# A change to a kernel

A Trainium2 kernel in raw Bass. Each change is traced through the code before it is run; then its result is given, and at the end why.

## The inputs

The reference program's inputs, by name, type and shape:

~~~text
x: float32 [16, 512, 128]
adj: float32 [512, 512]
L0_gnn_alpha_train: float32 [512]
L0_gnn_w: float32 [128, 128]
L0_gnn_d: float32 [128]
L0_gnn_fc_in_w: float32 [128, 128]
L0_gnn_fc_in_b: float32 [128]
L1_gnn_W1: float32 [128, 128]
L1_gnn_b1: float32 [128]
L1_gnn_W2: float32 [128, 128]
L1_gnn_b2: float32 [128]
~~~

## The kernel

This version passes the check below. Parts that the changes do not touch are left out, as marked.

~~~python
import numpy as np
import concourse.bass as bass
from concourse import mybir
from contextlib import ExitStack
F32 = mybir.dt.float32
ALU = mybir.AluOpType
ACT = mybir.ActivationFunctionType
AX = mybir.AxisListType
P = 128
N = 512
T = N // P
D = 128
B = 16
C = B * D
STEPS = 8
DT = 1.0 / STEPS
LEAF = 16
LEVELS = [32, 64, 128, 256, 512]
EPS = 2.0 ** -24
LN_EPS = 1e-5
TINY = 1e-34
BIG = 1024.0
CHUNKS = 24
SWEEPS = 4
SMALLEST = 1e-17
CHAIN = 8
WINDOW = P // 4
UNROLL = 4
NEWTON = 9
INV = 7
def shape_constants():
# ... lines 32 to 36 left out
    for s in range(INV):
        w = 1 << s
        sib[:, s] = (p[:, None] // (2 * w) == q[None] // (2 * w)) & (p[:, None] // w != q[None] // w)
    return {
        "c_ident": np.concatenate([np.eye(P), np.eye(P)[:, :1]], 1),
        "c_below": (k > c + 1).reshape(P, T * N),
# ... lines 43 to 55 left out
class Chain:
    def __init__(self, eng, sem):
        self.eng, self.sem, self.n = eng, sem, 0
    def __call__(self, ins):
        self.post(ins)
        self.sync()
    def post(self, ins):
        ins.then_inc(self.sem, 1)
        self.n += 1
    def sync(self):
        self.eng.wait_ge(self.sem, self.n)
    def mark(self, ins):
        self.post(ins)
        return self.n
    def wait(self, number):
        self.eng.wait_ge(self.sem, number)
    def restart(self):
        self.sync()
        self.eng.sem_clear(self.sem)
        self.n = 0
def take(eng, sem):
    eng.wait_ge(sem, 1)
    eng.sem_clear(sem)
def wide(ap, n):
    return ap.unsqueeze(2).broadcast_to([ap.shape[0], ap.shape[1], n])
def eig_gnn(nc, x, adj, alpha, w, d, fcw, fcb, W1, b1, W2, b2, consts, out, stop=99):
    ctx = ExitStack()
    with ctx:
        def sb(name, shape):
            return ctx.enter_context(nc.sbuf_tensor(name, shape, F32))
        def sem(name):
            return ctx.enter_context(nc.semaphore(name))
        ps = [ctx.enter_context(nc.psum_tensor(f"ps{i}", [P, N], F32)) for i in range(8)]
# ... lines 89 to 97 left out
        before = sb("before", [P, T, N])
# ... lines 99 to 101 left out
        h = sb("h", [P, T, C])
        hT = sb("hT", [P, B * N])
        al4 = sb("al4", [P, T])
        dcol = sb("dcol", [P, 1])
# ... lines 106 to 117 left out
        A = sb("A", [P, T, N])
        AsT = sb("AsT", [P, T, N])
        U = sb("U", [P, T, N])
# ... lines 121 to 123 left out
        drow = sb("drow", [P, N])
        erow = sb("erow", [P, N + 2])
        am = sb("am", [P, N + 8])
        qrow = sb("qrow", [P, N])
        small = sb("small", [P, 64])
        NL = N // LEAF
# ... lines 130 to 133 left out
        qs = sb("qs", [NL, 72])
        qspace = hT[0:NL, 0:2 * P * T]
        qraw = qspace[:, 0:2 * LEAF + 2].rearrange("p (a b) -> p a b", b=2)
        qfb = qspace[:, 64:66 + 2 * LEAF].rearrange("p (a b) -> p a b", b=2)
# ... lines 138 to 146 left out
        lamq = sb("lamq", [NL, LEAF])
        Vt = sb("Vt", [P, T, N])
        lam = sb("lam", [P, T])
        junk = sb("junk", [P, N])
# ... lines 151 to 166 left out
        s_dr = sem("s_dr")
        s_col = sem("s_col")
        s_p = sem("s_p")
        s_row = sem("s_row")
        s_am = sem("s_am")
        s_xn = sem("s_xn")
        s_n2 = sem("s_n2")
        s_nrm = sem("s_nrm")
        s_au = sem("s_au")
        s_tv = sem("s_tv")
        s_tri = sem("s_tri")
        s_q = sem("s_q")
        s_q1 = sem("s_q1")
        s_q1r = sem("s_q1r")
        s_q2 = sem("s_q2")
        s_q2r = sem("s_q2r")
        s_qr = sem("s_qr")
        s_qrr = sem("s_qrr")
        s_left = sem("s_left")
        s_leftp = sem("s_leftp")
        s_mored = sem("s_mored")
        s_morea = sem("s_morea")
        s_moreg = sem("s_moreg")
        s_morep = sem("s_morep")
        s_rot = sem("s_rot")
        s_rotd = sem("s_rotd")
        s_z = sem("s_z")
        s_vz = sem("s_vz")
        s_leaf = sem("s_leaf")
        s_v = sem("s_v")
        s_m = sem("s_m")
        s_as = sem("s_as")
        s_at2 = sem("s_at2")
        s_zdone = sem("s_zdone")
        s_ast = sem("s_ast")
        s_exp = sem("s_exp")
        s_wt = sem("s_wt")
# ... lines 204 to 265 left out
        split = ctx.enter_context(nc.sbuf_tensor("split", [P, 4, 2 * T], BF16))
        blocks = sb("blocks", [P, 6, N // LEVELS[0]])
        rows = [hT[:, i * 540:i * 540 + N + 2] for i in range(15)]
        perm16 = h[:, 1, 0:T * N // 2].bitcast(BF16).rearrange("p (t n) -> p t n", t=T)
        inv = h[:, 0, :].rearrange("p (t n) -> p t n", t=T)
# ... lines 271 to 274 left out
        NPART = 3
# ... lines 276 to 283 left out
        def windows(b):
            wl = max(b, P)
            return [(w, wl, range(w // P, (w + wl) // P)) for w in range(0, N, wl)]
        def window(b, j):
            wl = max(b, P)
            w0 = j * P // wl * wl
            return slice(w0, w0 + wl)
        def while_leaves_left(eng, more, ready, sweep, after=None):
            left = eng.alloc_register("leaves_left")
            eng.wait_ge(ready, 1)
            eng.sem_clear(ready)
            with eng.Fori(0, CHUNKS):
                eng.reg_load(left, more[0:1, 0:1].bitcast(mybir.dt.int32))
                with eng.If_ne(left, 0):
                    with eng.Fori(0, SWEEPS):
                        sweep()
                    if after:
                        after()
                    take(eng, ready)
        XN, AL, N2, NRM, NZ, SG, BETA, DLT, NDL, H2, R2, S, NKAP, NR2, INZ, RN = (small[:, i:i + 1] for i in range(16))
        KAP, AL2, SGZ, ALZ = (small[:, i:i + 1] for i in (24, 25, 26, 27))
        pc2, nextcol, ecol, again = (c4[:, i, :] for i in (9, 10, 11, 12))
        ucol, ucol0, pcol, qc, qc2, uc2, acol, xcol, anext = (c4[:, i, :] for i in (0, 1, 2, 3, 4, 5, 6, 7, 8))
        @block.sync
        def _(sp):
            sp.dma_start(m1[:, :, :], adj.rearrange("(j p) n -> p j n", p=P)).then_inc(ld_adj, 16)
            n = 0
            for dst, name in ((ident[:, :], "c_ident"), (step[:, :], "c_step"), (iota[:, :], "c_iota"),
                              (leafsel[:, :], "c_leaf"), (base4[:, :, :], "c_base"), (own[:, :, :], "c_own"),
                              (sib[:, :, :], "c_sib"), (upper[:, :], "c_upper"), (lower[:, :], "c_lower"),
                              (eye[:, :, :], "c_eye"), (before[:, :, :], "c_before"), (notafter[:, :, :], "c_notafter")):
                src = consts[name]
                if len(dst.shape) == 3:
                    src = src.rearrange("p (a b) -> p a b", a=dst.shape[1])
                sp.dma_start(dst, src).then_inc(ld_c, 16)
            sp.dma_start(al4[:, :], alpha.rearrange("(j p) -> p j", p=P), allow_slow_non_contiguous=True).then_inc(ld_w, 16)
            for dst, src in ((dcol, d), (b1col, b1)):
                sp.dma_start(dst[:, :], src.rearrange("(p o) -> p o", o=1)).then_inc(ld_w, 16)
# ... lines 322 to 331 left out
            if stop <= 2:
                sp.wait_ge(s_tri, 1)
                return
            sp.wait_ge(s_leaf, 1)
            sp.wait_ge(s_vz, 1)
            sp.wait_ge(s_zdone, 1)
            per = P // LEAF
            for b in range(NL):
                p0 = (b % per) * LEAF
                sp.dma_start(Vt[p0:p0 + LEAF, b // per, b * LEAF:(b + 1) * LEAF], Zq[b:b + 1, :, :]).then_inc(s_v, 16)
            for j in range(T):
                sp.dma_start(lam[:, j:j + 1], lamq[j * per:(j + 1) * per, :]).then_inc(s_v, 16)
            if stop <= 3:
                sp.wait_ge(s_v, 16 * (NL + T))
                return
            if stop <= 4:
                sp.wait_ge(s_vn, len(LEVELS))
                return
            for m in range(T):
                sp.wait_ge(s_y, m + 1)
# ... lines 352 to 355 left out
        def _(pe):
# ... lines 357 to 362 left out
                                            start=(j == 0), stop=(j == T - 1))
            last.then_inc(s_cs, 1)
            for m in range(T):
                for j in range(T):
                    last = nc.tensor.transpose(ps[1 + m][:, j * P:(j + 1) * P], m1[:, j, m * P:(m + 1) * P],
                                               ident[:, 0:P])
                last.then_inc(s_at, 1)
            def spread(bank, column, t=0):
                for j in range(t, T):
                    last = nc.tensor.transpose(bank[:, j * P:(j + 1) * P], column[:, j:j + 1].broadcast_to([P, P]),
                                               ident[:, 0:P])
                return last
            def spread_column(t):
                take(pe, s_col)
                spread(ps[0], acol, t).then_inc(s_row, 1)
            def spread_product(t):
                take(pe, s_p)
                spread(ps[1], pcol, t).then_inc(s_au, 1)
            pe.wait_ge(s_dg, 1)
            spread(ps[0], c4[:, 10, :]).then_inc(s_dr, 1)
            pe.wait_ge(s_as, 1)
            pe.wait_ge(s_adjfree, 2)
            for m in range(T):
                for j in range(T):
                    last = nc.tensor.transpose(ps[1 + m][:, j * P:(j + 1) * P], m3[:, j, m * P:(m + 1) * P],
                                               ident[:, 0:P])
            last.then_inc(s_ast, 1)
            pe.wait_ge(ld_w, 16 * 9)
            nc.tensor.transpose(ps[6][:, 0:P], wmat[:, :], ident[:, 0:P])
            nc.tensor.transpose(ps[6][:, P:2 * P], fcw_s[:, :], ident[:, 0:P]).then_inc(s_wt, 1)
            pe.wait_ge(s_wt2, 1)
            nc.tensor.matmul(ps[7][:, 0:P], wTd[:, :], wT[:, :], start=True, stop=True).then_inc(s_we, 1)
            pe.wait_ge(ld_x, 16 * T)
            pe.wait_ge(s_at2, 1)
            for b in range(B):
                if b >= 4:
                    pe.wait_ge(s_xe0, b - 3)
# ... lines 400 to 405 left out
            for n in range(B):
# ... lines 407 to 409 left out
                for i in range(4):
                    b = grp * 4 + i
                    last = nc.tensor.matmul(ps[2 + n % 4][:, i * D:(i + 1) * D],
                                            hT[:, b * N + j * P:b * N + (j + 1) * P], fcwT[:, :],
                                            start=True, stop=True)
                last.then_inc(s_h0, 1)
# ... lines 416 to 423 left out
            pe.wait_ge(s_xe0, 2 * B)
            def euler(grp, piece):
                m, i = piece // 4, piece % 4
                if piece == 0:
                    take(pe, s_eh)
                cols = slice(grp * N, (grp + 1) * N)
                nc.tensor.matmul(ps[2 + m][:, :], AsT[:, i, m * P:(m + 1) * P], h[:, i, cols],
                                 start=(i == 0), stop=False)
                at = (grp * 4 + i) * N + m * P
                last = nc.tensor.matmul(ps[2 + m][:, i * D:(i + 1) * D], hT[:, at:at + P], Wp[:, :],
                                        start=False, stop=False)
                if i == 3:
                    last = nc.tensor.matmul(ps[2 + m][:, :], dtI[:, :], xs[:, m, cols], start=False, stop=True)
                if piece == 15:
                    last.then_inc(s_mb, 1)
                b = ((grp - 1) % 4) * 4 + piece // 4
                if piece % 4 == 0:
                    take(pe, s_et)
                bank = ps[6 + (piece // 4) % 2]
                last = nc.tensor.transpose(bank[:, (piece % 4) * P:(piece % 4 + 1) * P],
                                           h[:, piece % 4, b * D:(b + 1) * D], ident[:, 0:P])
                if piece % 4 == 3:
                    last.then_inc(s_tb, 1)
            for t in range(T):
                with pe.Fori(0, 2):
                    for grp in range(4):
                        for piece in range(16):
                            spread_column(t)
                            euler(grp, piece)
                            spread_product(t)
            if stop <= 2:
                return
            def count_left():
                take(pe, s_left)
                nc.tensor.matmul(ps[0][0:1, 0:1], qs[:, 8:9], ones[0:NL, 0:1], start=True, stop=True).then_inc(s_leftp, 1)
            pe_left = pe.alloc_register("leaves_left")
            take(pe, s_morep)
            with pe.Fori(0, CHUNKS):
                pe.reg_load(pe_left, more_p[0:1, 0:1].bitcast(mybir.dt.int32))
                with pe.If_ne(pe_left, 0):
                    count_left()
                    take(pe, s_morep)
            if stop <= 3:
                return
            for li, b in enumerate(LEVELS):
                final = b == N
                pe.wait_ge(s_z1, li + 1)
                if li == 0:
                    pe.wait_ge(s_v, 16 * (NL + T))
                else:
                    pe.wait_ge(s_vn, li)
                spread(ps[0], lam)
                spread(ps[1], lanes[:, 0, :]).then_inc(s_zr, 1)
                pe.wait_ge(s_par, li + 1)
                for w0, wl, js in windows(b):
                    win = slice(w0, w0 + wl)
                    for j in js:
                        nc.tensor.matmul(ps[0][:, win], split[:, 3, j:j + 1].broadcast_to([P, P]), perm16[:, j, win],
                                         start=(j == js[0]), stop=(j == js[-1]))
                    for half in range(2):
                        for part in range(NPART):
                            for j in js:
                                last = nc.tensor.matmul(
                                    ps[2 + half][:, win],
                                    split[:, part, half * T + j:half * T + j + 1].broadcast_to([P, P]),
                                    perm16[:, j, win], start=(part == 0 and j == js[0]),
                                    stop=(part == NPART - 1 and j == js[-1]))
                last.then_inc(s_sr, 1)
                for r in range(T):
                    win = window(b, r)
                    js = range(win.start // P, win.stop // P)
                    for j in js:
                        last = nc.tensor.matmul(ps[4 + r][:, win], Vt[:, j, r * P:(r + 1) * P], m1[:, j, win],
                                                start=(j == js[0]), stop=(j == js[-1]))
                last.then_inc(s_srt, 1)
# ... lines 499 to 514 left out
                for w0, wl, js in windows(b):
                    win = slice(w0, w0 + wl)
                    for j in js:
                        for i in js:
                            lhs, rhs = (m3, A) if final else (A, m3)
                            last = nc.tensor.matmul(ps[j][:, win], lhs[:, i, j * P:(j + 1) * P], rhs[:, i, win],
                                                    start=(i == js[0]), stop=(i == js[-1]))
                last.then_inc(s_vp, 1)
            if stop <= 4:
                return
            pe.wait_ge(s_vn, len(LEVELS))
            for grp in range(T):
# ... lines 527 to 534 left out
            last.then_inc(s_utp, 1)
            with pe.Fori(0, INV):
                take(pe, s_wyb)
                for grp in range(T):
                    o = slice(grp * P, (grp + 1) * P)
                    nc.tensor.matmul(ps[5][:, o], WBt[:, grp, :], WX[:, grp, :], start=True, stop=True)
                    last = nc.tensor.matmul(ps[6][:, o], WB[:, grp, :], WXt[:, grp, :], start=True, stop=True)
                last.then_inc(s_wy1, 1)
                take(pe, s_wye)
                for grp in range(T):
                    o = slice(grp * P, (grp + 1) * P)
                    nc.tensor.matmul(ps[7][:, o], WXt[:, grp, :], WS1[:, grp, :], start=True, stop=True)
                    last = nc.tensor.matmul(ps[4][:, o], WX[:, grp, :], WS2[:, grp, :], start=True, stop=True)
                last.then_inc(s_wy2, 1)
            pe.wait_ge(s_ut, 1)
            pe.wait_ge(s_wyi, 1)
            for n, grp in enumerate(reversed(range(T))):
                if n:
                    pe.wait_ge(s_qv, n)
                for j in range(grp, T):
                    last = nc.tensor.matmul(ps[0][:, :], U[:, j, grp * P:(grp + 1) * P], Vt[:, j, :],
                                            start=(j == grp), stop=(j == T - 1))
                last.then_inc(s_y1, 1)
# ... lines 558 to 565 left out
            for i in range(T):
                for j in range(T):
                    last = nc.tensor.transpose(ps[i][:, j * P:(j + 1) * P], Vt[:, j, i * P:(i + 1) * P], ident[:, 0:P])
            last.then_inc(s_vt, 1)
            pe.wait_ge(s_vte, 1)
            for n in range(B + 2):
                if n < B:
                    if n >= 2:
                        pe.wait_ge(s_age, n - 1)
                    for j in range(T):
                        last = nc.tensor.matmul(ps[n % 2][:, :], xs[:, j, n * D:(n + 1) * D], Vt[:, j, :],
                                                start=(j == 0), stop=(j == T - 1))
                    last.then_inc(s_ag, 1)
# ... lines 579 to 589 left out
                        last = nc.tensor.matmul(ps[4 + n % 2][:, m * D:(m + 1) * D],
                                                hid[n % 2][:, m * P:(m + 1) * P], W2s[:, :], start=True, stop=True)
                    last.then_inc(s_m2, 1)
            pe.wait_ge(s_m2e, B)
            for n in range(T * 4):
                m, grp = n // 4, n % 4
                if n >= 2:
                    pe.wait_ge(s_ree, n - 1)
                for j in range(T):
                    last = nc.tensor.matmul(ps[6 + n % 2][:, :], A[:, j, m * P:(m + 1) * P],
                                            h[:, j, grp * N:(grp + 1) * N], start=(j == 0), stop=(j == T - 1))
                last.then_inc(s_re, 1)
        @block.gpsimd
        def _(pool):
            if stop <= 2:
                return
            z = Chain(pool, s_z)
            ts, tt = nc.gpsimd.tensor_scalar, nc.gpsimd.tensor_tensor
            nc.gpsimd.memset(zt[:, :, :], 0.0).then_inc(s_rotd, 1)
            def sweep():
                take(pool, s_rot)
                for i in range(LEAF - 2, -1, -1):
                    sn, cs = rots[:, i, 0:1], rots[:, i, 1:2]
                    z.post(ts(zt[:, 0:2, :], Zq[:, i:i + 2, :], cs, None, ALU.mult))
                    z(ts(zt[:, 2:4, :], Zq[:, i:i + 2, :], sn, None, ALU.mult))
                    z.post(tt(Zq[:, i + 1, :], zt[:, 1, :], zt[:, 2, :], ALU.add))
                    z(tt(Zq[:, i, :], zt[:, 0, :], zt[:, 3, :], ALU.subtract))
                z.restart()
                nc.gpsimd.tensor_copy(zt[:, 0, 0:1], zt[:, 1, 0:1]).then_inc(s_rotd, 1)
            while_leaves_left(pool, more_g, s_moreg, sweep)
            nc.gpsimd.tensor_copy(zt[:, 2, 0:1], zt[:, 3, 0:1]).then_inc(s_zdone, 1)
        @block.scalar
        def _(act):
            def layernorm_scalar(done):
                for j in range(T):
                    act.wait_ge(s_lnc, done + j + 1)
                    nc.scalar.activation(m1w[:, :], hT[:, j * C:(j + 1) * C] if done else h[:, j, :],
                                         ACT.Square).then_inc(s_lnq, 1)
                    act.wait_ge(s_lnv, done + j + 1)
                    nc.scalar.activation(lnv[:, 1, :], lnv[:, 0, :], ACT.Sqrt).then_inc(s_lns, 1)
            act.wait_ge(s_dsq, 1)
            nc.scalar.activation(c4[:, 9, :], c4[:, 8, :], ACT.Sqrt).then_inc(s_sq, 1)
            def householder(t):
                take(act, s_am)
                nc.scalar.activation(junk_a[:, t * P:N], am[:, t * P:N], ACT.Square, accum_out=XN).then_inc(s_xn, 1)
                take(act, s_n2)
                nc.scalar.activation(NRM, N2, ACT.Sqrt).then_inc(s_nrm, 1)
            act.wait_ge(ld_w, 16 * 9)
            nc.scalar.activation(c4[:, 13, :], al4[:, :], ACT.Exp, scale=-1.0).then_inc(s_exp, 1)
            act.wait_ge(s_ast, 1)
            for m in range(T):
                last = nc.scalar.activation(AsT[:, m, :], ps[1 + m][:, :], ACT.Copy)
            last.then_inc(s_at2, 1)
            for n in range(2 * B):
                b = n % B
                if n == 2 * B - 1:
                    nc.scalar.activation(junk_a[:, 0:1], ones[:, 0:1], ACT.Copy).then_inc(s_et, 1)
                act.wait_ge(s_xt0, n + 1)
                nc.scalar.activation(hT[:, b * N:(b + 1) * N], ps[2 + b % 4][:, :], ACT.Copy).then_inc(s_xe0, 1)
            def store_state(grp, piece):
                if piece % 4 == 3:
                    take(act, s_tb)
                    b = ((grp - 1) % 4) * 4 + piece // 4
                    nc.scalar.activation(hT[:, b * N:(b + 1) * N], ps[6 + (piece // 4) % 2][:, :],
                                         ACT.Copy).then_inc(s_et, 1)
                if piece == 15:
                    take(act, s_mb)
                    for m in range(T):
                        last = nc.scalar.activation(h[:, m, grp * N:(grp + 1) * N], ps[2 + m][:, :], ACT.Copy)
                    last.then_inc(s_eh, 1)
            for t in range(T):
                with act.Fori(0, 2):
                    for grp in range(4):
                        for piece in range(16):
                            householder(t)
                            store_state(grp, piece)
            layernorm_scalar(0)
            if stop <= 2:
                return
            def sweep():
                take(act, s_q1)
                nc.scalar.activation(qs[:, 1:2], qs[:, 0:1], ACT.Sqrt).then_inc(s_q1r, 1)
                for i in range(LEAF - 2, -1, -1):
                    take(act, s_qr)
                    nc.scalar.activation(qr[:, 1, i:i + 1], qr[:, 0, i:i + 1], ACT.Sqrt).then_inc(s_qrr, 1)
                    if i == LEAF - 8:
                        take(act, s_q2)
                        nc.scalar.activation(qs[:, 3:4], qs[:, 2:3], ACT.Sqrt).then_inc(s_q2r, 1)
            while_leaves_left(act, more_a, s_morea, sweep)
            if stop <= 3:
                return
            for li, b in enumerate(LEVELS):
                act.wait_ge(s_zzq, li + 1)
                nc.scalar.activation(rows[9][:, 1:N + 1], rows[4][:, 1:N + 1], ACT.Sqrt).then_inc(s_tau, 1)
                act.wait_ge(s_btp, li + 1)
                for i in range(T):
                    win = window(b, i)
                    last = nc.scalar.activation(m3[:, i, win], ps[i][:, win], ACT.Copy)
                last.then_inc(s_bt, 1)
                act.wait_ge(s_xq, li + 1)
                nc.scalar.activation(lanes[:, 30, :], lanes[:, 29, :], ACT.Sqrt).then_inc(s_xs, 1)
                act.wait_ge(s_xtp, li + 1)
                for i in range(T):
                    win = window(b, i)
                    last = nc.scalar.activation(A[:, i, win], ps[4 + i][:, win], ACT.Copy)
                last.then_inc(s_xt, 1)
                act.wait_ge(s_vp, li + 1)
                for j in range(T):
                    win = window(b, j)
                    last = nc.scalar.activation(Vt[:, j, win], ps[j][:, win], ACT.Copy)
                last.then_inc(s_vn, 1)
            if stop <= 4:
                return
            act.wait_ge(s_utp, 1)
            for grp in range(T):
                last = nc.scalar.activation(m2[:, grp, :], ps[grp][:, :], ACT.Copy)
            last.then_inc(s_ut, 1)
            for n in range(T):
                act.wait_ge(s_y1, n + 1)
                nc.scalar.activation(WX1, ps[0][:, :], ACT.Copy).then_inc(s_y1e, 1)
                act.wait_ge(s_y2, n + 1)
                nc.scalar.activation(WX2, ps[1][:, :], ACT.Copy).then_inc(s_y2e, 1)
            act.wait_ge(s_vt, 1)
            for i in range(T):
                last = nc.scalar.activation(A[:, i, :], ps[i][:, :], ACT.Copy)
            last.then_inc(s_vte, 1)
            for n in range(B):
                act.wait_ge(s_m1, n + 1)
                if n >= 2:
                    act.wait_ge(s_m2, n - 1)
                nc.scalar.activation(hid[n % 2], ps[2 + n % 2][:, :], ACT.Relu, bias=b1col[:, 0:1]).then_inc(s_m1e, 1)
            layernorm_scalar(T)
        @block.vector
        def _(dve):
# ... lines 724 to 795 left out
                                        fcb_r[:, :].unsqueeze(1).broadcast_to([P, 4, D]), ALU.add).then_inc(s_he0, 1)
            nc.vector.tensor_copy(junk[:, 0:1], ones[:, 0:1]).then_inc(s_eh, 1)
            dve.wait_ge(ld_t, 32)
            h_ = Chain(dve, s_tv)
            stt, ts, tt = nc.vector.scalar_tensor_tensor, nc.vector.tensor_scalar, nc.vector.tensor_tensor
            column = lambda tab, t, k: tab[:, t:T, bass.ds(k, 1)].rearrange("p j o -> p (j o)")
            def householder(w0, kk, last=False):
                t = w0 // P
                k = w0 + kk
                nk = k if last else k + 1
                w = slice(w0, N)
                on = slice(t, T)
                busy = T - t > 2
                def product(j):
                    if j < T:
                        h_.post(stt(out=m3[:, j, w], in0=A[:, j, w], scalar=1.0, in1=am[:, w],
                                    op0=ALU.mult, op1=ALU.mult, accum_out=xcol[:, j:j + 1]))
                def update_p(j):
                    if j < T:
                        h_.post(stt(out=A[:, j, w], in0=ps[1][:, w], scalar=uc2[:, j:j + 1], in1=A[:, j, w],
                                    op0=ALU.mult, op1=ALU.add))
                    return h_.n
                take(dve, s_row)
                if not busy:
                    h_.sync()
                    tt(am[:, w], ps[0][:, w], step[:, bass.ds(N - 2 - kk, N - w0)], ALU.mult).then_inc(s_am, 1)
                has_al = h_.mark(nc.vector.tensor_copy(AL, ps[0][:, bass.ds(nk, 1)]))
                u_used = has_al - 1
                h_.post(nc.vector.tensor_copy(drow[:, bass.ds(k, 1)], ps[0][:, bass.ds(k, 1)]))
                if busy:
                    if u_used:
                        h_.wait(u_used)
                    has_x = h_.mark(tt(am[:, w], ps[0][:, w], step[:, bass.ds(N - 2 - kk, N - w0)], ALU.mult))
                h_.post(tt(ucol0[:, on], acol[:, on], column(m1, t, k), ALU.mult))
                h_.wait(has_al)
                has_al2 = h_.mark(ts(AL2, AL, AL, TINY, ALU.mult, ALU.max))
                has_sign = h_.mark(ts(SG, AL, 0.0, 0.5, ALU.is_ge, ALU.subtract))
                h_.post(nc.vector.tensor_copy(nextcol[:, on], column(A, t, nk)))
                if busy:
# ... lines 835 to 837 left out
                    product(t + 1)
                else:
                    h_.post(nc.vector.tensor_copy(ecol[:, on], column(m2, t, k)))
                take(dve, s_xn)
                h_.wait(has_al2)
                tt(N2, AL2, XN, ALU.add).then_inc(s_n2, 1)
                if busy:
                    product(t + 2)
                else:
                    product(t)
                    product(t + 1)
                h_.wait(has_sign)
                h_.post(stt(out=SGZ, in0=XN, scalar=0.0, in1=SG, op0=ALU.is_gt, op1=ALU.mult))
                h_.post(stt(out=ALZ, in0=XN, scalar=0.0, in1=AL, op0=ALU.is_gt, op1=ALU.mult))
                h_.post(ts(INZ, XN, 0.0, None, ALU.is_equal))
                take(dve, s_nrm)
                inverse = h_.mark(nc.vector.reciprocal(RN, NRM))
                product(t + 3)
                h_.wait(inverse)
                h_(stt(out=RN, in0=RN, scalar=N2, in1=NRM, op0=ALU.mult, op1=ALU.add))
                has_u1 = h_.mark(stt(out=NDL, in0=SGZ, scalar=RN, in1=ALZ, op0=ALU.mult, op1=ALU.add))
                has_beta = h_.mark(ts(BETA, SGZ, RN, -1.0, ALU.mult, ALU.mult))
                h_.wait(has_u1)
                stt(out=pcol[:, on], in0=nextcol[:, on], scalar=NDL, in1=xcol[:, on],
                    op0=ALU.mult, op1=ALU.add).then_inc(s_p, 1)
                h_.wait(has_beta)
                has_h = h_.mark(stt(out=H2, in0=BETA, scalar=NDL, in1=INZ, op0=ALU.mult, op1=ALU.subtract))
                has_u = h_.mark(stt(out=ucol[:, on], in0=ecol[:, on], scalar=NDL, in1=ucol0[:, on],
                                    op0=ALU.mult, op1=ALU.add))
                h_.wait(has_h)
                has_h = h_.mark(nc.vector.reciprocal(NR2, H2))
                h_.post(stt(out=again[:, on], in0=nextcol[:, on], scalar=NDL, in1=xcol[:, on],
                            op0=ALU.mult, op1=ALU.add))
                has_p = h_.mark(nc.vector.tensor_copy(am[:, bass.ds(k + 1, 1)], NDL))
                h_.wait(has_h)
                h_.post(ts(uc2[:, on], ucol[:, on], NR2, None, ALU.mult))
                h_.wait(has_p)
                has_uc2 = h_.mark(ts(pc2[:, on], again[:, on], NR2, None, ALU.mult))
                h_.post(tt(erow[:, bass.ds(k, 1)], AL, NDL, ALU.subtract))
                h_.post(nc.vector.tensor_copy(column(U, t, k), ucol[:, on]))
                take(dve, s_au)
                if last:
                    h_.sync()
                    return
                has_s = h_.mark(stt(out=junk[:, w], in0=ps[1][:, w], scalar=1.0, in1=am[:, w],
                                    op0=ALU.mult, op1=ALU.mult, accum_out=S))
                h_.wait(has_uc2)
                has_next = h_.mark(stt(out=anext[:, on], in0=uc2[:, on], scalar=ps[1][:, bass.ds(k + 1, 1)],
                                       in1=nextcol[:, on], op0=ALU.mult, op1=ALU.add))
                h_.wait(has_s)
                has_kappa = h_.mark(tt(KAP, S, NR2, ALU.mult))
                update_p(t + 1)
                update_p(t + 2)
                h_.wait(has_kappa)
                has_q = h_.mark(stt(out=qc2[:, on], in0=uc2[:, on], scalar=KAP, in1=pc2[:, on],
                                    op0=ALU.mult, op1=ALU.add))
                update_p(t + 3)
                h_.wait(has_q)
                stt(out=acol[:, on], in0=qc2[:, on], scalar=NDL, in1=anext[:, on],
                    op0=ALU.mult, op1=ALU.add).then_inc(s_col, 1)
                last_p = update_p(t)
                for j in (*range(t + 1, T), t):
                    h_.wait(last_p if j == t else last_p - 1)
                    h_.post(stt(out=A[:, j, w], in0=am[:, w], scalar=qc2[:, j:j + 1], in1=A[:, j, w],
                                op0=ALU.mult, op1=ALU.add))
            h_(nc.vector.tensor_copy(anext, column(A, 0, 0)))
            h_.restart()
            nc.vector.tensor_copy(acol, anext).then_inc(s_col, 1)
            for w0 in range(0, N, WINDOW):
                if w0 % P:
                    h_(nc.vector.memset(am[:, w0 - WINDOW:w0], 0.0))
                    h_.restart()
                final = w0 == N - WINDOW
                with dve.Fori(0, WINDOW - (UNROLL if final else 0), UNROLL) as kk:
                    for n in range(UNROLL):
                        householder(w0, kk + n)
                    h_.restart()
            for n in range(UNROLL):
                householder(w0, WINDOW - UNROLL + n, n == UNROLL - 1)
            h_(nc.vector.memset(erow[:, N - 1:N + 2], 0.0))
            nc.vector.tensor_copy(junk[:, 0:1], ones[:, 0:1]).then_inc(s_tri, 1)
            if stop <= 2:
                return
            ln = Chain(dve, s_ln)
            per_batch = lambda ap: ap.rearrange("p (b d) -> p b d", b=B)
            def layernorm(j, done, a, b, centred, result):
                mean, var, sd = lnv[:, 2, :], lnv[:, 0, :], lnv[:, 1, :]
                if b is not None:
                    ln(nc.vector.tensor_tensor(centred, a, b, ALU.add))
                ln(nc.vector.tensor_reduce(mean, per_batch(centred), AX.X, ALU.add))
# ... lines 928 to 935 left out
                ln(nc.vector.reciprocal(lnv[:, 3, :], sd))
                return nc.vector.tensor_tensor(per_batch(result), per_batch(centred), wide(lnv[:, 3, :], D), ALU.mult)
            dve.wait_ge(s_eh, 1)
            for j in range(T):
                ln(layernorm(j, 0, xs[:, j, :], h[:, j, :], h[:, j, :], xs[:, j, :]))
            q = Chain(dve, s_q)
            def magnitude(out, x):
                return nc.vector.scalar_tensor_tensor(out=out, in0=x, scalar=-1.0, in1=x, op0=ALU.mult, op1=ALU.max)
            U32 = mybir.dt.uint32
            R = NL
            nc.vector.memset(Vt[:, :, :], 0.0).then_inc(s_vz, 1)
            ae, dleaf, eleaf = m3[:, 0, :], m3[:, 1, :], m3[:, 2, :]
            q(magnitude(ae, erow[:, 0:N]))
            q.post(nc.vector.tensor_copy(dleaf, drow[:, :]))
            q(nc.vector.tensor_copy(eleaf, erow[:, 0:N]))
            q.post(nc.vector.memset(eleaf[:, LEAF - 1::LEAF], 0.0))
            q(nc.vector.tensor_tensor(dleaf[:, LEAF - 1:N - LEAF:LEAF], dleaf[:, LEAF - 1:N - LEAF:LEAF],
# ... lines 953 to 963 left out
            LEFT, REV, FWD, RF = S1(8), S1(9), S1(10), S1(11)
# ... lines 965 to 967 left out
            D_, E_ = Dq[:, 0:LEAF], Eq[:, 0:LEAF]
# ... lines 969 to 979 left out
            W_ = lambda i: qw[:, i, :]
# ... lines 981 to 983 left out
            V_ = lambda i: qr[:, i, 0:LEAF]
            at = lambda tab, i: qr[:, tab, i:i + 1]
            X, ROOT, RI, U_, NSG, MAG, TT, FF, PP, GT, BM, GG, EM, SE, INJ, ER = range(16)
# ... lines 987 to 1000 left out
            def picked(acc, arr, onehot, scratch):
                q.post(stt(out=scratch, in0=arr, scalar=1.0, in1=onehot, op0=ALU.mult, op1=ALU.mult, accum_out=acc))
# ... lines 1003 to 1007 left out
            def two_by_two(n, slot):
# ... lines 1009 to 1056 left out
                elif (n, slot) == (7, 0):
                    take(dve, s_q2r)
                    q.post(nc.vector.reciprocal(RH, S1(3)))
                elif (n, slot) == (7, 1):
# ... lines 1061 to 1107 left out
            def rotation(i):
# ... lines 1109 to 1113 left out
                q.wait(ready)
                gt = q.mark(tt(at(GT, i + 1), Dq[:, i + 1:i + 2], at(PP, i + 2), ALU.subtract) if i < LEAF - 2 else
                            nc.vector.tensor_copy(at(GT, i + 1), Dq[:, i + 1:i + 2]))
                q.post(ts(qpair[:, NUM, i, 0:1], Fi, at(NSG, i), -1.0, ALU.mult, ALU.mult))
# ... lines 1118 to 1120 left out
                n = LEAF - 2 - i
                take(dve, s_qrr)
                inverse = q.mark(nc.vector.reciprocal(at(RI, i), at(ROOT, i)))
                two_by_two(n, 0)
# ... lines 1125 to 1133 left out
                SIN, COS = qraw[:, i, 0:1], qraw[:, i, 1:2]
                dot = q.mark(stt(out=pr(JUNK, i), in0=qraw[:, i, :], scalar=1.0, in1=pr(DOT, i),
                                 op0=ALU.mult, op1=ALU.mult, accum_out=at(TT, i)))
                if i:
# ... lines 1138 to 1147 left out
                    q.wait(ready)
                else:
                    q.wait(dot)
                    q.post(stt(out=at(ER, 0), in0=COS, scalar=at(TT, i), in1=Bi, op0=ALU.mult, op1=ALU.subtract))
                    q(ts(at(PP, i + 1), SIN, at(TT, i), None, ALU.mult))
            def sweep():
# ... lines 1154 to 1191 left out
                q(ts(two_l, ohl, TWO, None, ALU.mult))
                take(dve, s_q1r)
                q(stt(out=DEN, in0=S1(1), scalar=SG1, in1=DIF, op0=ALU.mult, op1=ALU.add))
                q.post(nc.vector.reciprocal(DEN, DEN))
# ... lines 1196 to 1211 left out
                q.post(tt(qr[:, ER, 1:LEAF], qr[:, ER, 1:LEAF], W_(21)[:, 0:LEAF - 1], ALU.add))
                take(dve, s_rotd)
                q.post(ts(rots[:, :, 0], two_l, SA, None, ALU.mult))
                q.post(ts(rots[:, :, 1], two_l, CA, 1.0, ALU.mult, ALU.add))
# ... lines 1216 to 1222 left out
            def count_left():
                nc.vector.tensor_copy(S1(62), S1(61)).then_inc(s_left, 1)
                take(dve, s_leftp)
                nc.vector.tensor_copy(more_a[:, :], ps[0][0:1, 0:1]).then_inc(s_morea, 1)
                nc.vector.tensor_copy(more_g[:, :], ps[0][0:1, 0:1]).then_inc(s_moreg, 1)
                nc.vector.tensor_copy(more_p[:, :], ps[0][0:1, 0:1]).then_inc(s_morep, 1)
                nc.vector.tensor_copy(more_d[:, :], ps[0][0:1, 0:1]).then_inc(s_mored, 1)
# ... lines 1230 to 1234 left out
            L = lambda i: lanes[:, i, :]
# ... lines 1236 to 1239 left out
            def own_value(dst, src):
                for j in range(T):
                    g.post(stt(out=junk[:, j * P:(j + 1) * P], in0=src[:, j * P:(j + 1) * P], scalar=1.0,
                               in1=ident[:, 0:P], op0=ALU.mult, op1=ALU.mult, accum_out=dst[:, j:j + 1]))
                g.sync()
            sg, ae2, u = qrow, am[:, 0:N], U_row
            ORG = small[:, 20:21]
            OWN, LOWOWN, OWNPEN = own_m[:, 0, :], own_m[:, 1, :], own_m[:, 2, :]
# ... lines 1248 to 1260 left out
            CHANGED = small[:, 28:29]
# ... lines 1262 to 1343 left out
                def close_pairs(which):
                    g.post(tt(t1, ds, before_of(12), ALU.subtract))
                    g(tt(t2, z2, before_of(4), ALU.add))
                    g.post(tt(t1, t1, t1, ALU.mult))
                    g(tt(t2, t2, t2, ALU.mult))
                    g.post(tt(t1, t1, z2, ALU.mult))
                    g(tt(each(t2), each(t2), wide(tol2, b), ALU.mult))
                    g(tt(t1, t1, before_of(4), ALU.mult))
                    g(tt(t1, t1, t2, ALU.is_le))
                    g(tt(which, t1, pv, ALU.mult))
                def rotate_pairs():
                    g.post(nc.vector.tensor_tensor_scan(zz, fl, z2, 0.0, ALU.mult, ALU.add))
                    g(nc.vector.tensor_tensor_scan(w, fl, zd, 0.0, ALU.mult, ALU.add))
                    g(nc.vector.reciprocal(rz, zz))
                    g(tt(t1, w, rz, ALU.mult))
                    g(tt(t1, t1, ds, ALU.subtract))
                    g(tt(t1, t1, fl, ALU.mult))
                    g(tt(dp, t1, ds, ALU.add))
                    close_pairs(newfl)
                    g(tt(t1, newfl, fl, ALU.not_equal))
                    g(nc.vector.tensor_reduce(CHANGED, t1, AX.X, ALU.max))
# ... lines 1365 to 1450 left out
                def shifted(origin):
                    g(stt(out=far, in0=nact, scalar=-BIG / 3, in1=origin, op0=ALU.mult, op1=ALU.add))
                    for j in range(T):
                        win = window(b, j)
                        g.post(stt(out=Dm[:, j, :], in0=dall[:, win], scalar=far[:, j:j + 1], in1=pen[:, win],
                                   op0=ALU.subtract, op1=ALU.add))
                    g.sync()
# ... lines 1458 to 1493 left out
                def distances():
                    g.post(tt(a_, t4, gR, ALU.add))
                    g(tt(bb, t4, nlast, ALU.mult))
                    g.post(tt(bb, gL, bb, ALU.subtract))
                    g(tt(x2, a_, nlast, ALU.mult))
                    g.post(tt(H, a_, bb, ALU.mult))
                    g(tt(x2, bb, x2, ALU.subtract))
                    g(tt(rhoH, H, rho4, ALU.mult))
# ... lines 1502 to 1571 left out
            with dve.Fori(0, INV) as s:
# ... lines 1573 to 1576 left out
                g(nc.vector.tensor_copy(WS1, bank(5)))
                nc.vector.tensor_copy(WS2, bank(6)).then_inc(s_wye, 1)
                take(dve, s_wy2)
                g.post(tt(WX, WX, bank(7), ALU.subtract))
# ... lines 1581 to 1599 left out
            for m in range(T):
# ... lines 1601 to 1604 left out
                dve.wait_ge(s_ree, 4 * (m + 1))
                layernorm(m, T, None, None, hT[:, m * C:(m + 1) * C], xs[:, m, :]).then_inc(s_y, 1)
_INS = ["x", "adj", "L0_gnn_alpha_train", "L0_gnn_w", "L0_gnn_d", "L0_gnn_fc_in_w", "L0_gnn_fc_in_b",
        "L1_gnn_W1", "L1_gnn_b1", "L1_gnn_W2", "L1_gnn_b2"]
STOP = 99
def kernel(**inputs):
# ... lines 1611 to 1614 left out
    for name in _INS:
        a = np.ascontiguousarray(inputs[name])
        arrays[f"in_{name}"] = a
        args.append(nc.dram_tensor(f"in_{name}", a.shape, mybir.dt.from_np(a.dtype), kind="ExternalInput").ap())
    for name, table in shape_constants().items():
        a = np.ascontiguousarray(table, dtype=np.float32)
        arrays[name] = a
        consts[name] = nc.dram_tensor(name, a.shape, F32, kind="ExternalInput").ap()
    out = nc.dram_tensor("out_0", (B, N, D), F32, kind="ExternalOutput").ap()
# ... lines 1624 to 1627 left out
~~~

## The check

Each version is built for the chip and then run in the instruction-level simulator with its race detector on. The run must end, and the outputs must be finite and agree with the reference within bounds. A version can fail by a data race, a semaphore race, a deadlock, NaN or inf, wrong values, a read of memory that it has not written, or a refusal by the build. The simulator fills memory that was never written with NaN and refuses most reads of bytes that still belong to an earlier tile. The race detector takes semaphore waits and drains, with what follows from them, as order. Queue order serves between TensorE's matmuls and transposes, except in the row-tile case below; on another engine it does not order a compute instruction's write after an earlier compute instruction's read, whatever the distance. It also counts as data races, when nothing orders them, two engines on one PSUM bank and 32-partition quadrant, reads included; two matmuls from different row tiles of one tiling mode into one bank and quadrant; and two Pool instructions in which different Q7 cores both read or both write the same 16 partitions, the cores being counted from each operand's start partition. A wait on an engine's compute instruction covers its earlier compute instructions. Most reads of SBUF or PSUM bytes last written under another tensor's name are refused, padding included.

## Change 1, to the kernel above

~~~diff
--- before.py
+++ after.py
@@ -182,6 +182,10 @@
         s_q2r = sem("s_q2r")
         s_qr = sem("s_qr")
         s_qrr = sem("s_qrr")
+        s_help = sem("s_help")
+        s_au7 = sem("s_au7")
+        s_up = [sem(f"s_up{i}") for i in range(2)]
+        s_added = [sem(f"s_added{i}") for i in range(2)]
         s_left = sem("s_left")
         s_leftp = sem("s_leftp")
         s_mored = sem("s_mored")
@@ -300,6 +304,9 @@
                     if after:
                         after()
                     take(eng, ready)
+        def helped(t):
+            return {0: (T - 1, T - 2), 1: (T - 1,)}.get(t, ())
+        upT = [Vt[:, i, :] for i in range(2)]
         XN, AL, N2, NRM, NZ, SG, BETA, DLT, NDL, H2, R2, S, NKAP, NR2, INZ, RN = (small[:, i:i + 1] for i in range(16))
         KAP, AL2, SGZ, ALZ = (small[:, i:i + 1] for i in (24, 25, 26, 27))
         pc2, nextcol, ecol, again = (c4[:, i, :] for i in (9, 10, 11, 12))
@@ -378,6 +385,8 @@
             def spread_product(t):
                 take(pe, s_p)
                 spread(ps[1], pcol, t).then_inc(s_au, 1)
+                if helped(t):
+                    spread(ps[7], pcol, t).then_inc(s_au7, 1)
             pe.wait_ge(s_dg, 1)
             spread(ps[0], c4[:, 10, :]).then_inc(s_dr, 1)
             pe.wait_ge(s_as, 1)
@@ -439,8 +448,7 @@
                 b = ((grp - 1) % 4) * 4 + piece // 4
                 if piece % 4 == 0:
                     take(pe, s_et)
-                bank = ps[6 + (piece // 4) % 2]
-                last = nc.tensor.transpose(bank[:, (piece % 4) * P:(piece % 4 + 1) * P],
+                last = nc.tensor.transpose(ps[6][:, (piece % 4) * P:(piece % 4 + 1) * P],
                                            h[:, piece % 4, b * D:(b + 1) * D], ident[:, 0:P])
                 if piece % 4 == 3:
                     last.then_inc(s_tb, 1)
@@ -605,6 +613,15 @@
                 return
             z = Chain(pool, s_z)
             ts, tt = nc.gpsimd.tensor_scalar, nc.gpsimd.tensor_tensor
+            def add_updates(t):
+                w = slice(t * P, N)
+                for i, j in enumerate(helped(t)):
+                    take(pool, s_up[i])
+                    tt(A[:, j, w], A[:, j, w], upT[i][:, w], ALU.add).then_inc(s_added[i], 1)
+            for t in range(T):
+                if helped(t):
+                    with pool.Fori(0, P):
+                        add_updates(t)
             nc.gpsimd.memset(zt[:, :, :], 0.0).then_inc(s_rotd, 1)
             def sweep():
                 take(pool, s_rot)
@@ -650,19 +667,27 @@
                 if piece % 4 == 3:
                     take(act, s_tb)
                     b = ((grp - 1) % 4) * 4 + piece // 4
-                    nc.scalar.activation(hT[:, b * N:(b + 1) * N], ps[6 + (piece // 4) % 2][:, :],
+                    nc.scalar.activation(hT[:, b * N:(b + 1) * N], ps[6][:, :],
                                          ACT.Copy).then_inc(s_et, 1)
                 if piece == 15:
                     take(act, s_mb)
                     for m in range(T):
                         last = nc.scalar.activation(h[:, m, grp * N:(grp + 1) * N], ps[2 + m][:, :], ACT.Copy)
                     last.then_inc(s_eh, 1)
+            def scale_updates(t):
+                w = slice(t * P, N)
+                if helped(t):
+                    take(act, s_help)
+                    take(act, s_au7)
+                for i, j in enumerate(helped(t)):
+                    nc.scalar.activation(upT[i][:, w], ps[7][:, w], ACT.Copy, scale=uc2[:, j:j + 1]).then_inc(s_up[i], 1)
             for t in range(T):
                 with act.Fori(0, 2):
                     for grp in range(4):
                         for piece in range(16):
                             householder(t)
                             store_state(grp, piece)
+                            scale_updates(t)
             layernorm_scalar(0)
             if stop <= 2:
                 return
@@ -811,7 +836,7 @@
                         h_.post(stt(out=m3[:, j, w], in0=A[:, j, w], scalar=1.0, in1=am[:, w],
                                     op0=ALU.mult, op1=ALU.mult, accum_out=xcol[:, j:j + 1]))
                 def update_p(j):
-                    if j < T:
+                    if j < T and j not in helped(t):
                         h_.post(stt(out=A[:, j, w], in0=ps[1][:, w], scalar=uc2[:, j:j + 1], in1=A[:, j, w],
                                     op0=ALU.mult, op1=ALU.add))
                     return h_.n
@@ -873,8 +898,12 @@
                 h_.post(ts(uc2[:, on], ucol[:, on], NR2, None, ALU.mult))
                 h_.wait(has_p)
                 has_uc2 = h_.mark(ts(pc2[:, on], again[:, on], NR2, None, ALU.mult))
-                h_.post(tt(erow[:, bass.ds(k, 1)], AL, NDL, ALU.subtract))
+                if not helped(t):
+                    h_.post(tt(erow[:, bass.ds(k, 1)], AL, NDL, ALU.subtract))
                 h_.post(nc.vector.tensor_copy(column(U, t, k), ucol[:, on]))
+                if helped(t):
+                    h_.wait(has_uc2)
+                    tt(erow[:, bass.ds(k, 1)], AL, NDL, ALU.subtract).then_inc(s_help, 1)
                 take(dve, s_au)
                 if last:
                     h_.sync()
@@ -896,8 +925,10 @@
                 stt(out=acol[:, on], in0=qc2[:, on], scalar=NDL, in1=anext[:, on],
                     op0=ALU.mult, op1=ALU.add).then_inc(s_col, 1)
                 last_p = update_p(t)
-                for j in (*range(t + 1, T), t):
-                    h_.wait(last_p if j == t else last_p - 1)
+                for j in (*(j for j in range(t + 1, T) if j not in helped(t)), t, *helped(t)):
+                    if j in helped(t):
+                        take(dve, s_added[helped(t).index(j)])
+                    h_.wait(last_p if j in (t, *helped(t)) else last_p - 1)
                     h_.post(stt(out=A[:, j, w], in0=am[:, w], scalar=qc2[:, j:j + 1], in1=A[:, j, w],
                                 op0=ALU.mult, op1=ALU.add))
             h_(nc.vector.tensor_copy(anext, column(A, 0, 0)))
~~~

### Trace

1. Hunks in order.
 - Six semaphores are added: `s_help`, `s_au7`, `s_up[0..1]`, `s_added[0..1]`.
 - `helped(t)` gives (3, 2) for t=0, (3,) for t=1 and () for t=2, 3. `upT` names `Vt[:, 0, :]` and `Vt[:, 1, :]`.
 - `spread_product` also spreads `pcol` into `ps[7]` and increments `s_au7`.
 - The Euler transposes, and later their ACT reader, use `ps[6]` only.
 - Pool adds `upT[i]` into `A[:, j, w]`.
 - ACT writes `upT[i]` from `ps[7]` scaled by `uc2[:, j]`.
 - DVE's `update_p` skips helped blocks. The `erow` write moves and increments `s_help` instead of `s_tv`.
 - The last A updates are reordered, with takes of `s_added`.

2. Trip counts. PE and ACT run 2·4·16 = 128 steps per t. Pool runs `Fori(0, P)` = 128 for t=0 and 128 for t=1. DVE runs four windows of 32 per t, also 128. The `last` return happens at t=3, where `helped` is empty, so no token is left over. The counts agree.

3. One bank for the Euler transposes: can PE overwrite `ps[6]` before ACT reads it? ACT presets `s_et` once at `n == 2 * B - 1`. Piece 0 takes that token. Piece 3 increments `s_tb`, and ACT reads `ps[6]` and increments `s_et`. Piece 4 runs `take(pe, s_et)` before its first transpose, so it waits for that very read. Pieces 8 and 12 and the next group's piece 0 behave alike. Only one token ever circulates, so the second bank was never used ahead. Closed by `take(pe, s_et)`.

4. `ps[7]`: PE writes it after `take(pe, s_p)`. ACT reads it after `take(act, s_au7)`. The next write needs DVE's next `s_p`, issued after `take(dve, s_added[...])`, which follows Pool's add, which follows ACT's `s_up`. For t=0 both reads are covered by i=0 and i=1; for t=1 there is one read and one token. The Trainium skill makes any two engines on one bank and quadrant a collision, but this chain separates them. ACT's read of `ps[6]` may overlap PE's write of `ps[7]`; those are different banks. The earlier matmul into `ps[7]` (`s_we`) has no reader in the ACT code printed; a DVE reader would precede `s_p` on DVE's queue.

5. Is `pcol` overwritten while PE still spreads it to `ps[7]`? `s_au` fires before that second spread, so `s_au` alone would not protect it. The next `out=pcol` follows both `s_added` takes, and those trace back through `s_au7`. Ordered for t=0 and t=1; later t has no second spread.

6. Is `uc2` ready for ACT, and kept? DVE posts `uc2`, then marks `pc2` as `has_uc2`, waits for it, and issues the `erow` instruction with `s_help`. ACT takes `s_help` first. The next `uc2` write comes after `s_added`. A per-partition scale is an operand ACTIVATE takes, by the Trainium skill's ScalarE page, and a PSUM source with an SBUF output is legal.

7. Does Pool's in-place add race with DVE on `A[:, j]`? In a t=0 step, the products read blocks 0 to 3 and `nextcol` reads its column before `s_help`; a wait on that instruction covers them and the previous step's updates. After `s_help`, DVE updates only A blocks 1 and 0 through `update_p`. `anext` uses `uc2`, `ps[1]` and `nextcol`, not A. Blocks 3 and 2 are touched only after their takes. Pool operands are all SBUF and start at partition 0, so each Q7 core keeps its own 16 partitions.

8. Wait numbers, t=0: let `has_kappa` = n. Then `update_p(1)` = n+1, blocks 2 and 3 post nothing, `has_q` = n+2, `update_p(0)` = n+3 = `last_p`. The loop order is 1, 0, 3, 2. Block 1 waits for n+2, which covers its own n+1; blocks 0, 3 and 2 wait for n+3. For t=1: `update_p(2)` = n+1, `has_q` = n+2, `last_p` = n+3, order 2, 1, 3. For t=2 the old order 3, 2 remains. In the next step, `u_used` is the last A update, now a helped block, and waiting for it covers the others. `nextcol` reads A after `h_.wait(has_al)`.

9. The moved `erow` write is no longer counted. Its reads of `AL` and `NDL` must precede their next writes. `take(dve, s_added)` follows `s_help` transitively, so they do. For `restart` at each four steps, no wait counts that instruction.

10. Semaphore reuse. `s_help` and `s_au7` are cleared by ACT before its scaled copies, and the next increments follow `s_added`. `s_up[i]` is cleared by Pool before its add; ACT's next increment needs the next `s_help`. `s_added[i]` is cleared by DVE before the next `s_help`. Each has one producer and alternates strictly.

11. Can the engines form a cycle? ACT order per step: norm, store, scale. The store at pieces 3 and 15 needs `s_tb` and `s_mb` from PE's `euler`, issued before PE waits for `s_p`. DVE reaches `s_p` after ACT's norm, which needs no store of the same step. Then PE gives both spreads, ACT scales, Pool adds and DVE resumes. At piece 4, `s_et` comes from step 3. No cycle.

12. Widths: ACT and Pool use `t * P` to N, DVE uses `w0` to N. At w0=96, Pool also adds into columns 0 to 95 of blocks 3 and 2. Are those read? Products and updates use `w`, and `nk` is at least w0, so they are dead within the reduction. `ps[7]` and `upT` are written over the same t·P range, so no unwritten bytes are read. Eliminated rows have u=0 and receive only reflections, so the added values stay finite.

13. `Vt` as scratch: each half is written by ACT before Pool reads it. The next ACT write follows `s_added` through `s_help`. DVE's later `memset(Vt)` follows the last takes and is signalled by `s_vz` before the DMAs. Earlier uses of `Vt` may lie in omitted lines; DVE and PE ones would be ordered by `s_help` and `s_au7`.

14. Pool's `memset(zt...)` now runs after 256 adds, but `s_rotd` is taken only in the sweep, after tridiagonalisation. It was unordered with the reduction before, so moving it later opens no new pairing. `update_p` arithmetic is unchanged: A + p·uc2, then am·qc2.

15. Weighing: no fault was found. The riskiest access is Pool's in-place add on `A[:, j, w]` beside DVE, closed by `s_help` before it and `take(dve, s_added[helped(t).index(j)])` after it. What stays open is small: hidden early uses of `Vt` and hidden lines of `householder`. The forecast is a pass.

Verdict before the run: it passes the check (chance of passing: 87 in 100).

### Result

The version passed the check.

## Why change 1 passed

A near version failed with a data race:

~~~text
PsumBankConflict: PSUM bank conflict (core 0): Activation READ(ps1) and the earlier DVE READ(ps1) both use PSUM bank 1, partitions 0-31, and nothing orders them: the earlier instruction is DVE instruction #105 and engine Activation is only synchronized with DVE instructions through #103.
[cut]
~~~

From that version to this one:

~~~diff
--- before.py
+++ after.py
@@ -184,4 +184,5 @@
         s_qrr = sem("s_qrr")
         s_help = sem("s_help")
+        s_au7 = sem("s_au7")
         s_up = [sem(f"s_up{i}") for i in range(2)]
         s_added = [sem(f"s_added{i}") for i in range(2)]
@@ -385,4 +386,6 @@
                 take(pe, s_p)
                 spread(ps[1], pcol, t).then_inc(s_au, 1)
+                if helped(t):
+                    spread(ps[7], pcol, t).then_inc(s_au7, 1)
             pe.wait_ge(s_dg, 1)
             spread(ps[0], c4[:, 10, :]).then_inc(s_dr, 1)
@@ -446,6 +449,5 @@
                 if piece % 4 == 0:
                     take(pe, s_et)
-                bank = ps[6 + (piece // 4) % 2]
-                last = nc.tensor.transpose(bank[:, (piece % 4) * P:(piece % 4 + 1) * P],
+                last = nc.tensor.transpose(ps[6][:, (piece % 4) * P:(piece % 4 + 1) * P],
                                            h[:, piece % 4, b * D:(b + 1) * D], ident[:, 0:P])
                 if piece % 4 == 3:
@@ -666,5 +668,5 @@
                     take(act, s_tb)
                     b = ((grp - 1) % 4) * 4 + piece // 4
-                    nc.scalar.activation(hT[:, b * N:(b + 1) * N], ps[6 + (piece // 4) % 2][:, :],
+                    nc.scalar.activation(hT[:, b * N:(b + 1) * N], ps[6][:, :],
                                          ACT.Copy).then_inc(s_et, 1)
                 if piece == 15:
@@ -677,6 +679,7 @@
                 if helped(t):
                     take(act, s_help)
+                    take(act, s_au7)
                 for i, j in enumerate(helped(t)):
-                    nc.scalar.activation(upT[i][:, w], ps[1][:, w], ACT.Copy, scale=uc2[:, j:j + 1]).then_inc(s_up[i], 1)
+                    nc.scalar.activation(upT[i][:, w], ps[7][:, w], ACT.Copy, scale=uc2[:, j:j + 1]).then_inc(s_up[i], 1)
             for t in range(T):
                 with act.Fori(0, 2):
@@ -899,8 +902,8 @@
                     h_.post(tt(erow[:, bass.ds(k, 1)], AL, NDL, ALU.subtract))
                 h_.post(nc.vector.tensor_copy(column(U, t, k), ucol[:, on]))
-                take(dve, s_au)
                 if helped(t):
                     h_.wait(has_uc2)
                     tt(erow[:, bass.ds(k, 1)], AL, NDL, ALU.subtract).then_inc(s_help, 1)
+                take(dve, s_au)
                 if last:
                     h_.sync()
~~~

The easiest place to break is the PSUM source of the scaled copies. After `take(dve, s_au)` DVE reads `ps[1]` for `junk`, for the `anext` scalar and in `update_p`, while ACT runs `scale_updates`, and nothing orders the two.

In the near version ACT read `ps[1][:, w]` too. The message says `Activation READ(ps1) and the earlier DVE READ(ps1)` share bank 1 and that ACT is synchronized only through #103, while the read is #105. The read is likely the `junk` product or its neighbour `anext`, since `s_help` comes just before them; the ids are not mapped to lines.

The passing version gives ACT its own copy: `spread(ps[7], pcol, t).then_inc(s_au7, 1)`, awaited by `take(act, s_au7)`. Bank 7 must also be free of the Euler transposes. DVE issues `s_col` before it takes `s_added`, so PE may run the next `euler` while ACT still reads `ps[7]`. Both the transposes and `store_state` therefore use `ps[6]` only, paced by the single `s_et` token.

The deciding rule is in the check and the Trainium skill's PSUM page: two engines on one bank and quadrant collide, reads included.

On a chip. No chip run of this version is shown, and a pass in the simulator leaves that open.

The trace in hindsight. The forecast was right. Step 4 came nearest: it gives `ps[7]` a closed PE, ACT, Pool, DVE chain. It never sets ACT's read against DVE's reads of `ps[1]`, the conflict of the near version, nor says that `euler` can run before `s_added`, which is why steps 3 and 4 need bank 7 free.

Step 14 is false: "after 256 adds". There are 256 calls of `add_updates`, with 128·2 + 128·1 = 384 adds.
Step 11 is false: "The store at pieces 3 and 15". `piece % 4 == 3` stores at 3, 7, 11 and 15; its no-cycle conclusion stands.

Step 8's numbers recount correctly. Step 12's finiteness and step 13's hidden uses of `Vt` were guesses; the pass settles both for the simulator.

To carry over. When work on a PSUM result is moved to a second engine, check every read the first engine still makes of that bank, and check that a replacement bank has no other writer running before the new reader finishes.
